# A change to a kernel

A Trainium2 kernel in raw Bass. Each change is traced through the code before it is run; then its result is given, and at the end why.

## The inputs

The reference program's inputs, by name, type and shape:

~~~text
x: float32 [10000, 128]
adj: float32 [10000, 10000]
L0_gnn_item_feat: float32 [10000, 128]
L0_gnn_W_item: float32 [128, 128]
L0_gnn_b_item: float32 [128]
L0_gnn_W_user: float32 [128, 128]
L0_gnn_b_user: float32 [128]
L1_gnn_W: float32 [128, 128]
L1_gnn_a: float32 [256, 1]
~~~

## The kernel

This version passes the check below. Parts that the changes do not touch are left out, as marked.

~~~python
from contextlib import ExitStack
import concourse.bass as bass
from concourse import mybir
ALU = mybir.AluOpType
ACT = mybir.ActivationFunctionType
F32 = mybir.dt.float32
U8 = mybir.dt.uint8
U32 = mybir.dt.uint32
AX_X = mybir.AxisListType.X
P = 128
D = 128
Q = 32
A = P // Q
IB = 512
TPB = IB // P
SB = 2 * IB
SPC = 8
LN_EPS = 1e-5
SLOPE = 0.2
F_CAP = 75.0
EMPTY = 1e-18
LOWEST = -3.0e38
def resnorm_two_graph_layers(nc, x, adj, item, w_item, b_item, w_user, b_user, w_att, a_att, out):
    N = x.shape[0]
    NB = N // IB
    TAIL = N - NB * IB
    TG = -(-TAIL // Q)
    TW = TG * Q
    STEPS = -(-N // P)
    WIN = STEPS * Q
    BASE = [0, WIN, 2 * WIN, N - WIN]
    DUP = 3 * WIN - BASE[3]
    NC = -(-STEPS // SPC)
    LS = STEPS - (NC - 1) * SPC
    NP = NB * IB + IB
    HC = NC // 2
    RAW = 5
    HG = IB // Q // 2
    PW = 2 * SPC * Q
    UPB = NC
    HALVES = 2 * NC
    NK = (NB + 1) // 2
    KW = IB + TAIL
    TZ = D + 2
    OD = D + 1
    SG = 4
    SGROUPS = -(-STEPS // SG)
    S1 = 64
    SPLIT = STEPS - 2 * SPC
    ITEM_GROUPS = [(0,), (1,), (2,)] + [(c, c + 1) for c in range(3, NC - 1, 2)] + [(NC - 1,)]
    WB = IB // 4
    assert NC % 2 == 0 and NB % 2 == 1 and UPB % RAW == 0 and 0 < DUP < P and TG > HG and NK == NC
    assert TAIL == 2 * P + 16 and S1 % SG == 0 and BASE[3] + S1 * Q <= NB * IB and BASE[3] + Q * Q <= (NB - 2) * IB
    def steps_of(c):
        return SPC if c < NC - 1 else LS
    with ExitStack() as ctx:
        def sb(name, shape, dt=F32):
            return ctx.enter_context(nc.sbuf_tensor(name, shape, dt))
        def sem(name):
            return ctx.enter_context(nc.semaphore(name))
        mask_dram = nc.dram_tensor("mask_scratch", [NB + 1, P, NC * WB], U32, kind="Internal").ap()
        x1_dram = nc.dram_tensor("x1_scratch", [NP, D], F32, kind="Internal").ap()
        t_dram = nc.dram_tensor("t_scratch", [1, NP], F32, kind="Internal").ap()
        s_dram = nc.dram_tensor("s_scratch", [1, NP], F32, kind="Internal").ap()
# ... lines 65 to 68 left out
        sums, quot, relu_p, exp_n, x1_in = (area_h[:, 2 * uw + i * SB:2 * uw + (i + 1) * SB] for i in range(5))
# ... lines 70 to 88 left out
        area_s = sb("area_s", [P, 4, IB])
        x_in = area_s[:, 0, :]
        x_t, yz = area_s[:, 1, :], area_s[:, 2, :]
        x1_rows = area_s[:, 3, :].rearrange("p (t d) -> p t d", d=D)
        o_out = area_s[:, 0:2, :].rearrange("p b (t d) -> p (b t) d", d=D)
# ... lines 94 to 97 left out
        ident = z_right[:, 0:P]
        ones = sb("ones", [P, P])
        drop_last = sb("drop_last", [P, P])
        w_in = sb("w_in", [P, 3, D])
        w_t = sb("w_t", [P, 3, D])
        a_cols = sb("a_cols", [P, 2])
# ... lines 104 to 111 left out
        empty_sums = sb("empty_sums", [P, 1])
        ts_col = sb("ts_col", [P, 2, TPB])
        ts_row = sb("ts_row", [2 * TPB, P])
        t_max = sb("t_max", [P, NB + 2])
        t_part = sb("t_part", [P, 1])
# ... lines 117 to 122 left out
        c_col = sb("c_col", [P, STEPS])
        den_inv = sb("den_inv", [P, 2 * TPB])
        stats = sb("stats", [P, 2 * TPB, 6])
        mv = sb("mv", [P, 2 * TPB, 2])
        std_o = sb("std_o", [P, 2 * TPB])
        rstd_o = sb("rstd_o", [P, 2 * TPB])
        mean_r = sb("mean_r", [P, 2 * TPB])
        banks = [ctx.enter_context(nc.psum_tensor(f"bank{i}", [P, IB], F32)) for i in range(8)]
        acc1 = banks[0:2]
        ps_z, ps_tst = banks[3:5], banks[5]
        item_banks = (banks[4:6], banks[2:4])
        h_banks = (banks[0:2], banks[6:8])
        ps_setup = banks[6:8]
        acc2 = (banks[0:2], banks[2:4])
        ps_out = banks[4:7]
        ps_top = banks[7]
        weights_loaded = sem("weights_loaded")
        constants_made = sem("constants_made")
        weights_turned = sem("weights_turned")
# ... lines 142 to 148 left out
        vectors_loaded = sem("vectors_loaded")
# ... lines 150 to 166 left out
        masks_stored = [sem("masks_stored0"), sem("masks_stored1")]
        x_loaded = sem("x_loaded")
        x_turned = sem("x_turned")
        relu_done = sem("relu_done")
        residual_added = sem("residual_added")
# ... lines 172 to 231 left out
        def blocks(eng, body):
            body(0, 0, IB, True)
            body(1, 1, IB, False)
            body(2, 0, IB, False)
            with eng.Fori(3, NB - 1, 2) as k:
                body(k, 1, IB, False)
                body(k + 1, 0, IB, False)
            body(NB, 1, TW, False)
        def super_blocks(eng, body):
            body(0, 0, SB, True)
            body(1, 1, SB, False)
            with eng.Fori(1, NK // 2 - 1) as half:
                body(2 * half, 0, SB, False)
                body(2 * half + 1, 1, SB, False)
            body(NK - 2, 0, SB, False)
            body(NK - 1, 1, KW, False)
        def is_first(k):
            return isinstance(k, int) and k == 0
        def tiles_of(width):
            return [(t, min(P, width - t * P)) for t in range(-(-width // P))]
        PARTS = [(0, IB // P), (IB // P, len(tiles_of(KW)))]
        def last_rows(n):
            return min(P, KW - n * P)
        def last_sums_at(t):
            return (ps_out[t // 2], (t % 2) * OD) if t < PARTS[0][1] else (ps_out[2], (t - PARTS[1][0]) * OD)
        def prob_of(k, b):
            late = isinstance(k, int) and k == NK - 1 and b >= SPLIT + SPC
            return prob_late[:, b - SPLIT - SPC, :] if late else prob[:, b % SPC, :]
        def load_adjacency(eng, k, u, width, quarters):
            pair, half, slot = u // 2, u % 2, u % RAW
            cols = PW if pair < HC - 1 else (SPC + LS) * Q
            if u >= RAW:
                v = u - RAW
                eng.wait_ge(half_turned, k * HALVES + 4 * (v // 2) + v % 2 + 3)
            elif not is_first(k):
                v = u + UPB - RAW
                eng.wait_ge(half_turned, (k - 1) * HALVES + 4 * (v // 2) + v % 2 + 3)
            for a in quarters:
                lo = BASE[a] + pair * PW
                if half == 0 or width == IB:
                    src = adj[bass.ds(k * IB + half * HG * Q, HG * Q), lo:lo + cols].rearrange("(g i) w -> i g w", i=Q)
                    dst = raw[a * Q:(a + 1) * Q, slot, :, 0:cols]
                else:
                    rows = TAIL - HG * Q
                    src = adj[N - rows:N, lo:lo + cols]
                    dst = raw[a * Q:a * Q + rows, slot, 0, 0:cols]
                eng.dma_start(dst, src).then_inc(adj_loaded[slot], 16)
        def load_items(eng, group, quarters):
            chunks = ITEM_GROUPS[group]
            n = steps_of(chunks[0])
            for a in quarters:
                lo = BASE[a] + chunks[0] * SPC * Q
                rows = item[lo:lo + len(chunks) * n * Q, :]
                home = h[a * Q:(a + 1) * Q, chunks[0] * SPC:chunks[0] * SPC + len(chunks) * n, :]
                if n == SPC:
                    rows = rows.rearrange("(c j s) d -> j c (s d)", c=len(chunks), j=Q)
                    home = home.rearrange("p (c s) d -> p c (s d)", c=len(chunks))
                else:
                    rows = rows.rearrange("(s j) d -> j s d", j=Q)
                eng.dma_start(home, rows).then_inc(item_loaded[group], 16)
        @block.sync
        def _(sp):
            sp.dma_start(w_in[:, 0, :], w_item).then_inc(w_item_loaded, 16)
            load_items(sp, 0, (0, 1))
            sp.dma_start(vectors[:, 0:D], b_item.rearrange("(a d) -> a d", a=1)).then_inc(vectors_loaded, 16)
            sp.dma_start(vectors[:, D:3 * D], a_att.rearrange("d a -> a d")).then_inc(vectors_loaded, 16)
            sp.dma_start(vectors[:, 3 * D:4 * D], b_user.rearrange("(a d) -> a d", a=1)).then_inc(vectors_loaded, 16)
            for group in range(1, len(ITEM_GROUPS)):
                load_items(sp, group, (0, 1))
            for u in range(RAW):
                load_adjacency(sp, 0, u, IB, (0, 1))
            for n, w in ((1, w_user), (2, w_att)):
                sp.dma_start(w_in[:, n, :], w).then_inc(weights_loaded, 16)
            sp.dma_start(x_in.rearrange("p (t d) -> p t d", d=D), x[0:IB, :].rearrange("(t p) d -> p t d", p=P)).then_inc(x_loaded, 16)
            def load_x(k, width):
                sp.wait_ge(x_turned, k)
                blocks_in = x_in.rearrange("p (b f) -> p b f", f=Q)
                for a in range(A):
                    cols = slice(a * Q, (a + 1) * Q)
                    if width == IB:
                        src = x[bass.ds(k * IB, IB), cols].rearrange("(b i) f -> i b f", i=Q)
                        sp.dma_start(blocks_in[a * Q:(a + 1) * Q, :, :], src).then_inc(x_loaded, 16)
                    else:
                        full = TAIL // Q
                        src = x[NB * IB:NB * IB + full * Q, cols].rearrange("(b i) f -> i b f", i=Q)
                        sp.dma_start(blocks_in[a * Q:(a + 1) * Q, 0:full, :], src).then_inc(x_loaded, 16)
                        rest = TAIL - full * Q
                        sp.dma_start(blocks_in[a * Q:a * Q + rest, full, :], x[N - rest:N, cols]).then_inc(x_loaded, 16)
            def block_loads(k, par, width, first):
                for u in range(UPB):
                    if first and u < RAW:
                        continue
                    if u == 0:
                        load_x(k, width)
                    load_adjacency(sp, k, u, width, (0, 1))
            blocks(sp, block_loads)
            def load_mask(k, par):
                for half in range(2):
                    src = mask_dram[bass.ds(2 * k + half, 1), :, :].rearrange("o p (c w) -> (o p) c w", w=WB)
                    sp.dma_start(packed_in[:, par, :, half * WB:(half + 1) * WB], src).then_inc(mask_loaded[par], 16)
            def load_x1(k):
                if not is_first(k):
                    sp.wait_ge(residual2_added, k)
                sp.dma_start(x1_in.rearrange("p (t d) -> p t d", d=D),
                             x1_dram[bass.ds(k * SB, SB), :].rearrange("(t p) d -> p t d", p=P)).then_inc(x1_loaded, 16)
            def load_t(part):
                for lo in ((0,) if part == 0 else (Q, 2 * Q)):
                    n = min(STEPS, lo + Q) - lo
                    for a in range(A):
                        src = t_dram[:, BASE[a] + lo * Q:BASE[a] + (lo + n) * Q].rearrange("o (s j) -> (o s) j", j=Q)
                        sp.dma_start(t_blocks[a * Q:a * Q + n, lo:lo + Q], src).then_inc(t_loaded[part], 16)
            def load_right(part):
                lo, hi = ((0, S1 // 2), (S1 // 2, S1), (S1, STEPS))[part]
                for a in range(A):
                    rows = x1_dram[BASE[a] + lo * Q:BASE[a] + hi * Q, :]
                    sp.dma_start(awh[a * Q:(a + 1) * Q, lo:hi, :], rows.rearrange("(s j) d -> j s d", j=Q)).then_inc(awh_loaded[part], 16)
            last = NB * HALVES
            sp.wait_ge(h_ready, NC)
# ... lines 350 to 367 left out
            sp.wait_ge(s_stored_dram, 16 * (NB + 1))
            sp.dma_start(f_row[:, SB:NP], s_dram[:, SB:NP].to_broadcast([P, NP - SB])).then_inc(s_loaded[1], 16)
            for half in range(2):
                sp.wait_ge(masks_stored[half], 16 * (NB + 1))
            def layer2(k, par, width, first):
                if not (isinstance(k, int) and k >= NK - 1):
                    if not (isinstance(k, int) and k >= NK - 2):
                        sp.wait_ge(mask_unpacked, (k + 1) * NC)
                        load_mask(k + 2, par)
                    load_x1(k + 1)
# ... lines 378 to 386 left out
        def _(pool):
            nc.gpsimd.memset(ones[:, :], 1.0).then_inc(constants_made, 1)
            nc.gpsimd.memset(ident, 0.0).then_inc(constants_made, 1)
            pool.wait_ge(constants_made, 2)
# ... lines 391 to 403 left out
                                    pattern=[[0, P]], channel_multiplier=1).then_inc(constants_made, 1)
            pool.wait_ge(constants_made, 6)
            nc.gpsimd.affine_select(out=drop_last[:, :], in_=drop_last[:, :], compare_op=ALU.not_equal, fill=0.0, base=2 - 2 * P,
                                    pattern=[[1, P]], channel_multiplier=1).then_inc(constants_made, 1)
            whole = DUP // Q
            pool.wait_ge(constants_made, 7)
            nc.gpsimd.memset(bit_inv[3 * Q:P, 0:whole], 0.0).then_inc(constants_made, 1)
            pool.wait_ge(constants_made, 8)
            nc.gpsimd.memset(bit_inv[3 * Q:3 * Q + DUP % Q, whole:whole + 1], 0.0).then_inc(constants_made, 1)
            pool.wait_ge(constants_made, 9)
            pool.wait_ge(h_ready, 1)
            nc.gpsimd.memset(h[3 * Q:P, 0:whole, :], 0.0).then_inc(h_cleared, 1)
            pool.wait_ge(h_cleared, 1)
            nc.gpsimd.memset(h[3 * Q:3 * Q + DUP % Q, whole:whole + 1, :], 0.0).then_inc(h_cleared, 1)
        @block.tensor
        def _(pe):
            def item_transposes(c):
                for group, chunks in enumerate(ITEM_GROUPS):
                    if c == chunks[0]:
                        pe.wait_ge(item_loaded[group], 16 * A)
                if c >= 2:
                    pe.wait_ge(item_turned_sb, c - 1)
                order = ident.rearrange("p (a g j) -> p g a j", a=A, j=Q // SPC) if steps_of(c) == SPC else ident
                for s in range(steps_of(c)):
                    to = item_banks[c % 2][s // 4][:, (s % 4) * P:(s % 4 + 1) * P]
                    mm = nc.tensor.transpose(to, h[:, c * SPC + s, :], order)
                mm.then_inc(item_turned, 1)
            def h_products(c):
                n = steps_of(c)
                pe.wait_ge(item_turned_sb, c + 1)
                if c >= 2:
                    pe.wait_ge(h_ready, c - 1)
                for s in range(n):
                    mm = nc.tensor.matmul(h_banks[c % 2][s // 4][:, (s % 4) * D:(s % 4 + 1) * D],
                                          item_t[:, c % 2, s * P:(s + 1) * P], w_t[:, 0, :], start=True, stop=True)
                mm.then_inc(h_product, 1)
            def keep_busy(bank, n):
                for _ in range(n):
                    nc.tensor.matmul(bank[:, 0:P], ones[:, :], ones[:, :], start=True, stop=True)
            pe.wait_ge(constants_made, 1)
            keep_busy(banks[1], 13)
            pe.wait_ge(constants_made, 3)
            pe.wait_ge(w_item_loaded, 16)
            nc.tensor.transpose(ps_setup[0][:, 0:D], w_in[:, 0, :], ident).then_inc(w_item_turned, 1)
            item_transposes(0)
            item_transposes(1)
            pe.wait_ge(vectors_loaded, 48)
            nc.tensor.matmul(ps_setup[1][:, 0:D], ones[0:1, :], vectors[0:1, 0:D], start=True, stop=True)
            for n, lo in enumerate((2 * D, D, 3 * D)):
                mm = nc.tensor.matmul(ps_setup[1][:, D + n:D + n + 1], vectors[0:1, lo:lo + D], ones[0:1, 0:1], start=True, stop=True)
            mm.then_inc(vectors_spread, 1)
            pe.wait_ge(w_item_turned_sb, 1)
            for c in range(NC):
                if 1 <= c < NC - 1:
                    item_transposes(c + 1)
                if c == 1:
                    pe.wait_ge(vectors_sb, 1)
                h_products(c)
            def weight_products(c):
                if c == 4:
                    pe.wait_ge(weights_loaded, 16 * 2)
                    for n in (1, 2):
                        mm = nc.tensor.transpose(banks[3 + n][:, 0:D], w_in[:, n, :], ident)
                    mm.then_inc(weights_turned, 1)
                if c == 5:
                    pe.wait_ge(x_loaded, 16)
                    for t in range(TPB):
                        mm = nc.tensor.transpose(banks[2][:, t * P:(t + 1) * P], x_in[:, t * D:(t + 1) * D], ident)
                    mm.then_inc(first_x_turned, 1)
                if c == 6:
                    pe.wait_ge(weights_turned_sb, 1)
                    nc.tensor.matmul(banks[3][:, 0:2], w_t[:, 2, :], a_cols[:, :], start=True, stop=True).then_inc(wa_product, 1)
                if c == 7:
                    pe.wait_ge(wa_sb, 1)
                    nc.tensor.matmul(ps_setup[0][:, 0:2], ones[:, :], w_ts[:, :], start=True, stop=True)
                    pe.wait_ge(constants_made, 7)
                    nc.tensor.matmul(ps_setup[1][:, 0:D], drop_last[:, :], w_in[:, 2, :], start=True, stop=True).then_inc(setup_products, 1)
            def z_rows(k, width):
                pe.wait_ge(residual_added, k + 1)
                if is_first(k):
                    pe.wait_ge(z_right_made, 1)
                else:
                    pe.wait_ge(x1_rows_ready, k)
                for t, m in tiles_of(width):
                    mm = nc.tensor.matmul(ps_z[t // 2][0:m, (t % 2) * TZ:(t % 2 + 1) * TZ], yz[:, t * P:t * P + m], z_right[:, :],
                                          start=True, stop=True)
                mm.then_inc(z_rows_ready, 1)
            def scores_back(k):
                pe.wait_ge(scores_made, k + 1)
                if not is_first(k):
                    pe.wait_ge(scores_sb, k)
                nc.tensor.transpose(ps_tst[0:2 * TPB, 0:P], ts_col[:, :, :].rearrange("p o t -> p (o t)"), ident).then_inc(scores_turned, 1)
            def contract(k, par, width, first):
                live = width if width == IB else TAIL
                for c in range(NC):
                    if first:
                        pe.wait_ge(h_ready, c + 1)
                        if c == 0:
                            pe.wait_ge(h_cleared, 2)
                    pe.wait_ge(half_turned, k * HALVES + 2 * c + 2)
                    if c == 0 and not (isinstance(k, int) and k < 2):
                        pe.wait_ge(relu_done, k - 1)
                    if c == (8 if first else 4):
                        pe.wait_ge(x_turned, k + 1)
                        if first:
                            pe.wait_ge(weights_turned_sb, 1)
                        nc.tensor.matmul(acc1[par][:, 0:live], w_t[:, 1, :], x_t[:, 0:live], start=False, stop=False)
                    for s in range(steps_of(c)):
                        mm = nc.tensor.matmul(acc1[par][:, 0:live], h[:, c * SPC + s, :],
                                              adj_t[:, c % 2, s * width:s * width + live],
                                              start=(c == 0 and s == 0), stop=(c == NC - 1 and s == LS - 1))
                    mm.then_inc(chunk_contracted, 1)
                    if first:
                        weight_products(c)
                    else:
                        if c == 2:
                            z_rows(k - 1, IB)
                        if c == 7:
                            scores_back(k - 1)
            blocks(pe, contract)
            z_rows(NB, TAIL)
            pe.wait_ge(top_partial, 1)
            nc.tensor.transpose(ps_top[0:1, 0:P], t_part[:, :], ident).then_inc(top_turned, 1)
            pe.wait_ge(top_found, 1)
            nc.tensor.matmul(ps_top[:, P:P + 1], ones[0:1, :], t_top[0:1, 0:1], start=True, stop=True).then_inc(top_broadcast, 1)
            scores_back(NB)
            def out_products(k, width):
                pe.wait_ge(sums_sb, 2 * (k + 1))
                if not is_first(k):
                    pe.wait_ge(exp_done, k)
                for t, m in tiles_of(width):
                    mm = nc.tensor.matmul(ps_out[t // 3][0:m, (t % 3) * OD:(t % 3 + 1) * OD], sums[:, t * P:t * P + m], w_fin[:, :],
                                          start=True, stop=True)
                mm.then_inc(out_product, 1)
            def layer2(k, par, width, first):
                if not (isinstance(k, int) and k < 2):
                    pe.wait_ge(sums_sb, 2 * (k - 1))
                for b in range(STEPS):
                    if first and b % SG == 0:
                        pe.wait_ge(right_ready, b // SG + 1)
                    pe.wait_ge(weights_made, k * STEPS + b + 1)
                    now = prob_of(k, b)
                    left = nc.tensor.matmul(acc2[par][0][:, 0:IB], awh[:, b, :], now[:, 0:IB], start=b == 0, stop=b == STEPS - 1)
                    if isinstance(k, int) and k == NK - 1 and b >= SPLIT:
                        if b == STEPS - 1:
                            left.then_inc(last_contracted, 1)
                        continue
                    nc.tensor.matmul(acc2[par][1][:, 0:width - IB], awh[:, b, :], now[:, IB:width],
                                     start=b == 0, stop=b == STEPS - 1).then_inc(step_contracted, 1)
                    if b == 6 and not first:
                        out_products(k - 1, SB)
                    if first and b == 40:
                        pe.wait_ge(x1_summed, NB + 1)
                        for t in range(TPB):
                            mm = nc.tensor.matmul(ps_top[:, 0:1], x1_acc[:, t * P:(t + 1) * P], ones[:, 0:1],
                                                  start=t == 0, stop=t == TPB - 1)
                        mm.then_inc(x1_sum_product, 1)
            super_blocks(pe, layer2)
            def last_products(part):
                pe.wait_ge(sums_sb, 2 * (NK - 1) + part + 1)
                for t in range(*PARTS[part]):
                    bank, at = last_sums_at(t)
                    mm = nc.tensor.matmul(bank[:, at:at + OD], sums[:, t * P:(t + 1) * P], w_fin[:, :], start=True, stop=True)
                mm.then_inc(last_product, 1)
            for b in range(SPLIT, STEPS):
                right = nc.tensor.matmul(acc2[1][1][:, 0:TAIL], awh[:, b, :], prob_of(NK - 1, b)[:, IB:KW], start=False, stop=b == STEPS - 1)
                if b == SPLIT + 2:
                    pe.wait_ge(exp_done, NK - 1)
                    last_products(0)
            right.then_inc(last_contracted, 1)
            last_products(1)
        @block.vector
        def _(dve):
            dve.wait_ge(w_item_turned, 1)
            nc.vector.tensor_copy(w_t[:, 0, :], ps_setup[0][:, 0:D]).then_inc(w_item_turned_sb, 1)
            dve.wait_ge(vectors_spread, 1)
            nc.vector.tensor_copy(a_cols[:, :], ps_setup[1][:, D:D + 2])
            nc.vector.tensor_copy(b_user_col[:, :], ps_setup[1][:, D + 2:D + 3])
            nc.vector.tensor_copy(b_item_row[:, :], ps_setup[1][:, 0:D]).then_inc(vectors_sb, 1)
            dve.wait_ge(vectors_sb, 1)
            def half_transposed(k, c, half, width):
                u = 2 * (c // 2) + half
                steps = steps_of(c)
                groups = HG if half == 0 or width == IB else TG - HG
                if c % 2 == 0:
                    dve.wait_ge(adj_loaded[u % RAW], (k * (UPB // RAW) + u // RAW + 1) * (16 * A))
                if half == 0 and not (is_first(k) and c < 2):
                    dve.wait_ge(chunk_contracted, k * NC + c - 1)
                    dve.wait_ge(mask_made, k * NC + c - 1)
                dst = adj_t[:, c % 2, 0:steps * width].rearrange("p (s g i) -> p s g i", s=steps, i=Q)[:, :, half * HG:half * HG + groups, :]
                src = raw[:, u % RAW, 0:groups, (c % 2) * SPC * Q:((c % 2) * SPC + steps) * Q].rearrange("p g (s i) -> p s g i", i=Q)
                nc.vector.transpose(dst, src).then_inc(half_turned, 1)
            def residual(k, width):
                dve.wait_ge(relu_done, k + 1)
                nc.vector.tensor_tensor(yz[:, 0:width], yz[:, 0:width], x_t[:, 0:width], ALU.add).then_inc(residual_added, 1)
            def x_transposed(k, width):
                if is_first(k):
                    dve.wait_ge(first_x_turned, 1)
                    nc.vector.tensor_copy(x_t, banks[2][:, :]).then_inc(x_turned, 1)
                    return
                dve.wait_ge(x_loaded, (1 if width == IB else 5) * 16 + 64 * k)
                dve.wait_ge(residual_added, k)
                nc.vector.transpose(x_t[:, 0:width], x_in[:, 0:width]).then_inc(x_turned, 1)
            def z_of(t):
                return ps_z[t // 2], (t % 2) * TZ
            def row_stats1(k, width):
                dve.wait_ge(z_rows_ready, k + 1)
                tiles = tiles_of(width)
                for t, m in tiles:
                    bank, at = z_of(t)
                    last = nc.vector.bn_stats(stats[0:m, t, :], bank[0:m, at:at + D])
                last.then_inc(norm1_stats, 1)
                dve.wait_ge(norm1_stats, k + 1)
                nc.vector.nop(nofuse=True)
                for t, m in tiles:
                    last = nc.vector.bn_aggr(mv[0:m, t, :], stats[0:m, t, :])
                last.then_inc(norm1_moments, 1)
            def scores(k, width):
                nt = len(tiles_of(width))
                dve.wait_ge(norm1_deviations, k + 1)
                nc.vector.reciprocal(rstd_o[:, 0:nt], std_o[:, 0:nt]).then_inc(norm1_reciprocals, 1)
                dve.wait_ge(norm1_reciprocals, k + 1)
                if not is_first(k):
                    dve.wait_ge(scores_turned, k)
                for q in range(-(-nt // 2)):
                    m = min(2, nt - 2 * q)
                    last = nc.vector.tensor_tensor(ts_col[:, :, 2 * q:2 * q + m].rearrange("p o t -> p t o"),
                                                   ps_z[q][:, 0:m * TZ].rearrange("p (t d) -> p t d", d=TZ)[:, :, D:TZ],
                                                   rstd_o[:, 2 * q:2 * q + m, None].to_broadcast([P, m, 2]), ALU.mult)
                last.then_inc(scores_made, 1)
                dve.wait_ge(scores_made, k + 1)
                if width == IB:
                    nc.vector.reduce_max(t_max[:, bass.ds(k, 1)], ts_col[:, 0, :], AX_X).then_inc(t_max_taken, 1)
                else:
                    nc.vector.reduce_max(t_max[:, NB:NB + 1], ts_col[:, 0, 0:2], AX_X)
                    nc.vector.tensor_copy(t_max[0:TAIL - 2 * P, NB + 1:NB + 2], ts_col[0:TAIL - 2 * P, 0, 2:3]).then_inc(t_max_taken, 1)
            def normed(k, width):
                if not is_first(k):
                    dve.wait_ge(x1_stored_dram, 16 * k)
                    dve.wait_ge(x1_summed, k)
                for t, m in tiles_of(width):
                    bank, at = z_of(t)
                    last = nc.vector.tensor_scalar(x1_rows[0:m, t, :], bank[0:m, at:at + D], mv[0:m, t, 0:1],
                                                   rstd_o[0:m, t:t + 1], ALU.subtract, ALU.mult)
                last.then_inc(x1_rows_ready, 1)
            def summed(k, width):
                dve.wait_ge(x1_rows_ready, k + 1)
                if width == IB:
                    nc.vector.tensor_tensor(x1_acc[:, :], x1_acc[:, :], x1_rows.rearrange("p t d -> p (t d)"), ALU.add).then_inc(x1_summed, 1)
                else:
                    dve.wait_ge(x1_summed, k)
                    nc.vector.tensor_tensor(x1_acc[:, 0:2 * D], x1_acc[:, 0:2 * D], x1_rows[:, 0:2, :].rearrange("p t d -> p (t d)"), ALU.add)
                    live = TAIL - 2 * P
                    nc.vector.tensor_tensor(x1_acc[0:live, 2 * D:3 * D], x1_acc[0:live, 2 * D:3 * D], x1_rows[0:live, 2, :], ALU.add).then_inc(x1_summed, 1)
            packs = packing[:, :].rearrange("p (s w) -> p s w", w=WB)
            def pack1(k, c, width):
                dve.wait_ge(mask_made, k * NC + c + 1)
                w = width // 4
                m = mask_out[:, c % 2, 0:SPC * width].bitcast(U32).rearrange("p (s w) -> p s w", s=SPC)
                nc.vector.scalar_tensor_tensor(out=packs[:, 0:4, 0:w], in0=m[:, 0:4, :], scalar=4, in1=m[:, 4:8, :],
                                               op0=ALU.logical_shift_left, op1=ALU.bitwise_or).then_inc(packed_to_4, 1)
            def pack2(k, c, width):
                dve.wait_ge(packed_to_4, k * NC + c + 1)
                w = width // 4
                nc.vector.scalar_tensor_tensor(out=packs[:, 4:6, 0:w], in0=packs[:, 0:2, 0:w], scalar=2, in1=packs[:, 2:4, 0:w],
                                               op0=ALU.logical_shift_left, op1=ALU.bitwise_or).then_inc(packed_to_2, 1)
            def pack3(k, c, width):
                dve.wait_ge(packed_to_2, k * NC + c + 1)
                if c % HC == 0 and not is_first(k):
                    dve.wait_ge(masks_stored[c // HC], 16 * k)
                w = width // 4
                at = (c % HC) * WB
                nc.vector.scalar_tensor_tensor(out=packed[:, c // HC, at:at + w], in0=packs[:, 4, 0:w], scalar=1,
                                               in1=packs[:, 5, 0:w], op0=ALU.logical_shift_left, op1=ALU.bitwise_or).then_inc(packed_to_1, 1)
            for c in range(NC):
# ... lines 679 to 684 left out
                for q in range(-(-n // 4)):
                    m = min(4, n - 4 * q)
                    last = nc.vector.tensor_tensor(h[:, c * SPC + 4 * q:c * SPC + 4 * q + m, :],
                                                   h_banks[c % 2][q][:, 0:m * D].rearrange("p (s d) -> p s d", d=D),
                                                   b_item_row[:, None, :].to_broadcast([P, m, D]), ALU.add)
                last.then_inc(h_ready, 1)
            def transposes(k, par, width, first):
                for c in range(NC):
# ... lines 693 to 704 left out
                    if first and c == 5:
                        dve.wait_ge(weights_turned, 1)
                        for n in (1, 2):
                            last = nc.vector.tensor_copy(w_t[:, n, :], banks[3 + n][:, 0:D])
                        last.then_inc(weights_turned_sb, 1)
                    if first and c == 7:
                        dve.wait_ge(wa_product, 1)
                        nc.vector.tensor_copy(w_ts[:, :], banks[3][:, 0:2]).then_inc(wa_sb, 1)
                    if first and c == 9:
                        dve.wait_ge(setup_products, 1)
# ... lines 715 to 730 left out
            blocks(dve, transposes)
            def unpack(k, par, width, c, steps=None):
                w = width // 4
                lo, hi = steps or (0, steps_of(c))
# ... lines 735 to 739 left out
                if not (is_first(k) and c < 2):
                    dve.wait_ge(weights_made, k * STEPS + ((c - 1) * SPC if c > 0 else -LS))
                done = nc.vector.tensor_tensor(unpacked[:, c % 2, lo:hi, 0:w], packed_in[:, par, c, None, 0:w].to_broadcast([P, n, w]),
                                               bit_of[:, lo:hi, None].to_broadcast([P, n, w]), ALU.bitwise_and)
                if hi == steps_of(c):
                    done.then_inc(mask_unpacked, 1)
# ... lines 746 to 757 left out
            nc.vector.tensor_scalar(shift[:, 2:3], top, -1.0, F_CAP / (1.0 - SLOPE), ALU.mult, ALU.add)
            nc.vector.tensor_scalar(shift[:, 0:1], top, -1.0, None, ALU.mult)
            nc.vector.tensor_scalar(shift[:, 1:2], top, 1.0 - SLOPE, None, ALU.mult).then_inc(shifts_made, 1)
            def capped(k):
                dve.wait_ge(s_loaded[0 if is_first(k) else 1], 16)
                mine = f_row[:, 0:SB] if is_first(k) else f_row[:, bass.ds(k * SB, SB)]
                nc.vector.tensor_scalar(mine, mine, shift[:, 2:3], None, ALU.min).then_inc(s_capped, 1)
            def ab_columns(part):
                lo, hi = (0, Q) if part == 0 else (Q, STEPS)
                dve.wait_ge(columns_made, part + 1)
                nc.vector.tensor_tensor(ab_col[:, lo:hi], a_col[:, lo:hi], bit_inv[:, lo:hi], ALU.mult).then_inc(ab_made, 1)
# ... lines 769 to 773 left out
            def empty_rows():
                dve.wait_ge(x1_sum_product, 1)
                nc.vector.tensor_scalar(not_last[:, :], ident[:, P - 1:P], -1.0, 1.0, ALU.mult, ALU.add).then_inc(empty_steps, 1)
                dve.wait_ge(empty_steps, 1)
                nc.vector.scalar_tensor_tensor(out=empty_part[:, :], in0=ps_top[:, 0:1], scalar=EMPTY / N, in1=not_last[:, :],
                                               op0=ALU.mult, op1=ALU.mult).then_inc(empty_steps, 1)
                dve.wait_ge(empty_steps, 2)
                nc.vector.scalar_tensor_tensor(out=empty_sums[:, :], in0=ident[:, P - 1:P], scalar=EMPTY, in1=empty_part[:, :],
                                               op0=ALU.mult, op1=ALU.add).then_inc(empty_made, 1)
            def denominators(bank, n):
                return bank[:, 0:n * OD].rearrange("p (t d) -> p t d", d=OD)[:, :, D:OD]
            def reciprocals_of(k, width):
                nt = len(tiles_of(width))
                dve.wait_ge(out_product, k + 1)
                for q in range(-(-nt // 3)):
                    m = min(3, nt - 3 * q)
                    last = nc.vector.reciprocal(den_inv[:, 3 * q:3 * q + m, None], denominators(ps_out[q], m))
                last.then_inc(reciprocals, 1)
            def row_stats2(k, width):
# ... lines 793 to 800 left out
                dve.wait_ge(residual2_added, k + 1)
                nc.vector.nop(nofuse=True)
                for t, m in tiles_of(width):
                    last = nc.vector.bn_stats(stats[0:m, t, :], quot[0:m, t * D:(t + 1) * D])
                last.then_inc(norm2_stats, 1)
                dve.wait_ge(norm2_stats, k + 1)
                nc.vector.nop(nofuse=True)
                for t, m in tiles_of(width):
                    last = nc.vector.bn_aggr(mv[0:m, t, :], stats[0:m, t, :])
                last.then_inc(norm2_moments, 1)
            def scales2(k, width):
                nt = len(tiles_of(width))
                dve.wait_ge(norm2_deviations, k + 1)
                nc.vector.reciprocal(rstd_o[:, 0:nt], std_o[:, 0:nt]).then_inc(norm2_steps, 1)
                dve.wait_ge(norm2_steps, 2 * k + 1)
                nc.vector.scalar_tensor_tensor(out=mean_r[:, 0:nt], in0=mv[:, 0:nt, 0:1].rearrange("p t o -> p (t o)"), scalar=-1.0,
                                               in1=rstd_o[:, 0:nt], op0=ALU.mult, op1=ALU.mult).then_inc(norm2_steps, 1)
# ... lines 818 to 867 left out
            def last_part(part):
                lo, hi = PARTS[part]
                n, mine, order = hi - lo, slice(lo * D, hi * D), range(lo, hi)
                per_bank = 2 if part == 0 else n
                dve.wait_ge(last_product, part + 1)
                for t in range(lo, hi, per_bank):
                    done = nc.vector.reciprocal(den_inv[:, t:t + per_bank, None], denominators(last_sums_at(t)[0], per_bank))
                done.then_inc(last_reciprocal, 1)
                dve.wait_ge(last_reciprocal, part + 1)
                nc.vector.nop(nofuse=True)
                for t in range(lo, hi, per_bank):
                    sums_in = last_sums_at(t)[0][:, 0:per_bank * OD].rearrange("p (t d) -> p t d", d=OD)[:, :, 0:D]
                    done = nc.vector.tensor_tensor(relu_p[:, t * D:(t + per_bank) * D].rearrange("p (t d) -> p t d", d=D), sums_in,
                                                   den_inv[:, t:t + per_bank, None].to_broadcast([P, per_bank, D]), ALU.mult)
                done.then_inc(last_quotient, 1)
                dve.wait_ge(last_quotient, part + 1)
# ... lines 884 to 891 left out
                dve.wait_ge(last_residual, part + 1)
                nc.vector.nop(nofuse=True)
                for t in order:
                    m = last_rows(t)
                    done = nc.vector.bn_stats(stats[0:m, t, :], quot[0:m, t * D:(t + 1) * D])
                done.then_inc(last_stats, 1)
                dve.wait_ge(last_stats, part + 1)
                nc.vector.nop(nofuse=True)
                for t in order:
                    m = last_rows(t)
                    done = nc.vector.bn_aggr(mv[0:m, t, :], stats[0:m, t, :])
                done.then_inc(norm2_moments, 1)
                dve.wait_ge(norm2_deviations, NK + part)
                nc.vector.reciprocal(rstd_o[:, lo:hi], std_o[:, lo:hi]).then_inc(norm2_steps, 1)
                dve.wait_ge(norm2_steps, 2 * (NK - 1 + part) + 1)
                nc.vector.scalar_tensor_tensor(out=mean_r[:, lo:hi], in0=mv[:, lo:hi, 0:1].rearrange("p t o -> p (t o)"), scalar=-1.0,
                                               in1=rstd_o[:, lo:hi], op0=ALU.mult, op1=ALU.mult).then_inc(norm2_steps, 1)
                dve.wait_ge(norm2_steps, 2 * (NK - 1 + part) + 2)
                dve.wait_ge(rows_stored, 32 * (NK - 1))
                nc.vector.nop(nofuse=True)
                for t in order if part == 0 else (lo, lo + 2):
                    m = last_rows(t)
                    done = nc.vector.tensor_scalar(o_out[0:m, t, :], quot[0:m, t * D:(t + 1) * D], rstd_o[0:m, t:t + 1], mean_r[0:m, t:t + 1],
                                                   ALU.mult, ALU.add)
                    if part == 1 or t == hi - 1:
                        done.then_inc(last_rows_dve, 1)
            last_part(0)
            last_part(1)
        @block.scalar
        def _(act):
            load_items(act, 0, (2, 3))
            act.wait_ge(constants_made, 1)
            nc.scalar.copy(table_warm[:, 0:1], ones[:, 0:1])
            for group in range(1, len(ITEM_GROUPS)):
                load_items(act, group, (2, 3))
            for c in range(NC):
                act.wait_ge(item_turned, c + 1)
                if c in (2, 4, 6):
                    load_adjacency(act, 0, (c - 2) // 2, IB, (2, 3))
                if c >= 2:
                    act.wait_ge(h_product, c - 1)
                n = steps_of(c)
                turned = item_t[:, c % 2, 0:n * P].rearrange("p (q s) -> p s q" if n == SPC else "p (s q) -> p s q", s=n)
                for q in range(-(-n // 4)):
                    m = min(4, n - 4 * q)
                    last = nc.scalar.copy(turned[:, 4 * q:4 * q + m, :], item_banks[c % 2][q][:, 0:m * P].rearrange("p (s q) -> p s q", s=m))
                last.then_inc(item_turned_sb, 1)
            for u in range(3, RAW):
                load_adjacency(act, 0, u, IB, (2, 3))
            def mask_chunk(k, c, width):
                act.wait_ge(half_turned, k * HALVES + 2 * c + 2)
                if not (is_first(k) and c < 2):
                    act.wait_ge(packed_to_4, k * NC + c - 1)
                w = steps_of(c) * width
                nc.scalar.activation(mask_out[:, c % 2, 0:w], adj_t[:, c % 2, 0:w], ACT.Sign).then_inc(mask_made, 1)
            def store_masks(k, half):
                act.wait_ge(packed_to_1, k * NC + (half + 1) * HC)
                act.dma_start(mask_dram[bass.ds(k, 1), :, half * HC * WB:(half + 1) * HC * WB].rearrange("o p w -> (o p) w"),
                              packed[:, half, :]).then_inc(masks_stored[half], 16)
            def loads_ahead(k, c, nxt):
                for u in (c + RAW - 1, c + RAW):
                    if u < UPB:
                        load_adjacency(act, k, u, IB if nxt else TW, (2, 3))
                    elif nxt:
                        load_adjacency(act, k + 1, u - UPB, nxt, (2, 3))
            def relu(k, par, width):
                act.wait_ge(chunk_contracted, NC * (k + 1))
                if not is_first(k):
                    act.wait_ge(z_rows_ready, k)
                nc.scalar.activation(yz[:, 0:width], acc1[par][:, 0:width], ACT.Relu, bias=b_user_col[:, 0:1]).then_inc(relu_done, 1)
            def deviations(k, width):
                nt = len(tiles_of(width))
                act.wait_ge(norm1_moments, k + 1)
                if not is_first(k):
                    act.wait_ge(norm1_reciprocals, k)
                nc.scalar.activation(std_o[:, 0:nt], mv[:, 0:nt, 1:2].rearrange("p t o -> p (t o)"), ACT.Sqrt,
                                     bias=eps_col[:, 0:1]).then_inc(norm1_deviations, 1)
            def x1_stored(k):
                act.wait_ge(x1_rows_ready, k + 1)
                act.dma_start(x1_dram[bass.ds(k * IB, IB), :].rearrange("(t p) d -> p t d", p=P), x1_rows).then_inc(x1_stored_dram, 16)
            def scores_out(k):
                act.wait_ge(scores_turned, k + 1)
                if not is_first(k):
                    act.wait_ge(t_stored_dram, 16 * k)
                    act.wait_ge(s_stored_dram, 16 * k)
                nc.scalar.copy(ts_row[:, :], ps_tst[0:2 * TPB, 0:P]).then_inc(scores_sb, 1)
                act.wait_ge(scores_sb, k + 1)
                act.dma_start(t_dram[:, bass.ds(k * IB, IB)].rearrange("o (t p) -> (o t) p", p=P), ts_row[0:TPB, :]).then_inc(t_stored_dram, 16)
                act.dma_start(s_dram[:, bass.ds(k * IB, IB)].rearrange("o (t p) -> (o t) p", p=P), ts_row[TPB:2 * TPB, :]).then_inc(s_stored_dram, 16)
            def layer1(k, par, width, first, nxt=IB):
                for c in range(NC):
# ... lines 983 to 998 left out
                    if isinstance(k, int) and k == NB and c == 7:
                        act.wait_ge(half_turned, k * HALVES + 2 * 8)
                        act.wait_ge(s_stored_dram, 16 * (NB - 2))
                        act.dma_start(f_row[:, 0:SB], s_dram[:, 0:SB].to_broadcast([P, SB])).then_inc(s_loaded[0], 16)
            layer1(0, 0, IB, True)
            layer1(1, 1, IB, False)
            layer1(2, 0, IB, False)
# ... lines 1006 to 1014 left out
            def columns(part):
                lo, hi = (0, Q) if part == 0 else (Q, STEPS)
                act.wait_ge(t_cols_made, part + 1)
                t = t_cols[:, lo:hi]
                nc.scalar.activation(a_col[:, lo:hi], t, ACT.Exp, bias=shift[:, 0:1])
                nc.scalar.activation(c_col[:, lo:hi], t, ACT.Exp, bias=shift[:, 1:2], scale=-(1.0 - SLOPE)).then_inc(columns_made, 1)
            def f_part(k):
                act.wait_ge(s_capped, k + 1)
                mine = f_row[:, 0:SB] if is_first(k) else f_row[:, bass.ds(k * SB, SB)]
                nc.scalar.activation(mine, mine, ACT.Exp, bias=shift[:, 1:2], scale=1.0 - SLOPE).then_inc(f_ready, 1)
            def right_factors(lo, hi):
                for g in range(lo // SG, -(-hi // SG)):
                    n = min(hi, (g + 1) * SG)
                    for b in range(g * SG, n):
                        nc.scalar.activation(awh[:, b, 0:D - 1], awh[:, b, 0:D - 1], ACT.Copy, scale=ab_col[:, b:b + 1])
                    nc.scalar.copy(awh[:, g * SG:n, D - 1:D], ab_col[:, g * SG:n, None]).then_inc(right_ready, 1)
            act.wait_ge(shifts_made, 1)
            columns(0)
# ... lines 1033 to 1046 left out
            def layer2(k, par, width, first):
# ... lines 1048 to 1062 left out
                for t, m in tiles_of(width):
                    mine, sums_in = slice(t * D, (t + 1) * D), ps_out[t // 3][0:m, (t % 3) * OD:(t % 3) * OD + D]
                    nc.scalar.activation(relu_p[0:m, mine], sums_in, ACT.Relu, scale=den_inv[0:m, t:t + 1])
                for t, m in tiles_of(width):
                    mine, sums_in = slice(t * D, (t + 1) * D), ps_out[t // 3][0:m, (t % 3) * OD:(t % 3) * OD + D]
                    last = nc.scalar.activation(exp_n[0:m, mine], sums_in, ACT.Exp, scale=den_inv[0:m, t:t + 1])
                last.then_inc(exp_done, 1)
# ... lines 1070 to 1081 left out
                act.wait_ge(rows_ready, k + 1)
                rows = out[bass.ds(k * SB, SB), :].rearrange("(t p) d -> p t d", p=P)
                for t in (0, TPB):
                    act.dma_start(rows[:, t:t + TPB, :], o_out[:, t:t + TPB, :]).then_inc(rows_stored, 16)
                if not (isinstance(k, int) and k >= NK - 2):
                    f_part(k + 2)
# ... lines 1088 to 1090 left out
            def last_part(part):
                lo, hi = PARTS[part]
                mine, width = slice(lo * D, hi * D), IB if part == 0 else TAIL
                nc.scalar.activation(table_warm[:, 1:2], eps_col[:, :], ACT.Exp)
                act.wait_ge(last_contracted, part + 1)
# ... lines 1096 to 1117 left out
_INS = ['x', 'adj', 'L0_gnn_item_feat', 'L0_gnn_W_item', 'L0_gnn_b_item', 'L0_gnn_W_user', 'L0_gnn_b_user', 'L1_gnn_W', 'L1_gnn_a']
def kernel(**inputs):
# ... lines 1120 to 1125 left out
    for name in _INS:
        a = _np.ascontiguousarray(inputs[name])
        arrays[f"in_{name}_dram"] = a
        args.append(nc.dram_tensor(f"in_{name}_dram", a.shape, _mybir.dt.from_np(a.dtype), kind="ExternalInput").ap())
    out = nc.dram_tensor("out_0_dram", inputs['x'].shape, _mybir.dt.float32, kind="ExternalOutput").ap()
# ... lines 1131 to 1134 left out
~~~

## The check

Each version is built for the chip and then run in the instruction-level simulator with its race detector on. The run must end, and the outputs must be finite and agree with the reference within bounds. A version can fail by a data race, a semaphore race, a deadlock, NaN or inf, wrong values, a read of memory that it has not written, or a refusal by the build. The simulator fills memory that was never written with NaN and refuses most reads of bytes that still belong to an earlier tile.

## Change 1, to the kernel above

~~~diff
--- before.py
+++ after.py
@@ -300,9 +300,8 @@
                 load_items(sp, group, (0, 1))
             for u in range(RAW):
                 load_adjacency(sp, 0, u, IB, (0, 1))
-            for n, w in ((1, w_user), (2, w_att)):
-                sp.dma_start(w_in[:, n, :], w).then_inc(weights_loaded, 16)
-            sp.dma_start(x_in.rearrange("p (t d) -> p t d", d=D), x[0:IB, :].rearrange("(t p) d -> p t d", p=P)).then_inc(x_loaded, 16)
+            sp.dma_start(w_in[:, 1, :], w_user).then_inc(weights_loaded, 16)
+            sp.dma_start(x_in, x[0:IB, :].rearrange("(p t) d -> p (t d)", t=TPB)).then_inc(x_loaded, 16)
             def load_x(k, width):
                 sp.wait_ge(x_turned, k)
                 blocks_in = x_in.rearrange("p (b f) -> p b f", f=Q)
@@ -441,7 +440,11 @@
                 for _ in range(n):
                     nc.tensor.matmul(bank[:, 0:P], ones[:, :], ones[:, :], start=True, stop=True)
             pe.wait_ge(constants_made, 1)
-            keep_busy(banks[1], 13)
+            for a in range(A):
+                rows = slice(a * Q, (a + 1) * Q)
+                nc.tensor.matmul((banks[0], banks[1], banks[6], banks[7])[a][:, 0:2 * P], ones[rows, :],
+                                 ones[rows, None, :].to_broadcast([Q, 2, P]), start=True, stop=True, tile_position=(a * Q, 0))
+            keep_busy(banks[1], 6)
             pe.wait_ge(constants_made, 3)
             pe.wait_ge(w_item_loaded, 16)
             nc.tensor.transpose(ps_setup[0][:, 0:D], w_in[:, 0, :], ident).then_inc(w_item_turned, 1)
@@ -521,12 +524,15 @@
                         if c == 7:
                             scores_back(k - 1)
             blocks(pe, contract)
+            keep_busy(ps_out[2], 4)
             z_rows(NB, TAIL)
+            keep_busy(ps_out[2], 10)
             pe.wait_ge(top_partial, 1)
             nc.tensor.transpose(ps_top[0:1, 0:P], t_part[:, :], ident).then_inc(top_turned, 1)
             pe.wait_ge(top_found, 1)
             nc.tensor.matmul(ps_top[:, P:P + 1], ones[0:1, :], t_top[0:1, 0:1], start=True, stop=True).then_inc(top_broadcast, 1)
             scores_back(NB)
+            keep_busy(ps_out[2], 15)
             def out_products(k, width):
                 pe.wait_ge(sums_sb, 2 * (k + 1))
                 if not is_first(k):
@@ -599,7 +605,8 @@
             def x_transposed(k, width):
                 if is_first(k):
                     dve.wait_ge(first_x_turned, 1)
-                    nc.vector.tensor_copy(x_t, banks[2][:, :]).then_inc(x_turned, 1)
+                    nc.vector.tensor_copy(x_t.rearrange("p (i t) -> p i t", t=TPB),
+                                      banks[2][:, :].rearrange("p (t i) -> p i t", t=TPB)).then_inc(x_turned, 1)
                     return
                 dve.wait_ge(x_loaded, (1 if width == IB else 5) * 16 + 64 * k)
                 dve.wait_ge(residual_added, k)
@@ -938,6 +945,7 @@
                 last.then_inc(item_turned_sb, 1)
             for u in range(3, RAW):
                 load_adjacency(act, 0, u, IB, (2, 3))
+            act.dma_start(w_in[:, 2, :], w_att).then_inc(weights_loaded, 16)
             def mask_chunk(k, c, width):
                 act.wait_ge(half_turned, k * HALVES + 2 * c + 2)
                 if not (is_first(k) and c < 2):
~~~

### Trace

1. The hunks, in order.
 - sync: the loop loading `w_user` and `w_att` becomes one `w_user` load into `w_in[:, 1, :]` (`weights_loaded`). The load of x block 0 into `x_in` changes layout from "(t p) d -> p t d" to "(p t) d -> p (t d)" (`x_loaded`).
 - tensor, opening: 13 warm-up matmuls on `banks[1]` become four matmuls with `tile_position=(a * Q, 0)` into banks 0, 1, 6, 7, columns 0:256, plus 6 on `banks[1]`.
 - tensor, after `blocks(pe, contract)`: three `keep_busy(ps_out[2], ...)` runs of 4, 10 and 15, writing `banks[6][:, 0:128]`.
 - vector: the first copy into `x_t` is permuted between `banks[2]` and `x_t`.
 - scalar: the `w_att` load into `w_in[:, 2, :]` is issued after the item loop (`weights_loaded`).

2. Layout of x block 0. The source view has IB = 512 rows and TPB = 4, so partition p takes rows 4p..4p+3: `x_in[p, t*128 + d] = x[4p+t, d]`. Both sides are [128, 512], and t (stride 128) merges with d (stride 1). Partition 0 holds rows 0..3, partition 64 holds 256..259, partition 127 holds 508..511.
 PE then runs `transpose(banks[2][:, t * P:(t + 1) * P], x_in[:, t * D:(t + 1) * D], ident)`, so `banks[2][d, t*128+i] = x[4i+t, d]`.
 The new copy reads "p (t i) -> p i t", element (i, t) at t*128+i, and writes "p (i t) -> p i t", element (i, t) at 4i+t. Hence `x_t[d, 4i+t] = x[4i+t, d]`. Trips: (0,0) moves column 0 to 0; (64,1) moves column 192 to 257, row 257; (127,3) moves 511 to 511. Column n of `x_t` is row n of x, as before, and that agrees with `acc1` columns and the residual.

3. Legality of that copy. One PSUM input, fp32, 4-byte aligned, written to SBUF; dim 0 steps one row on both sides. The strided PSUM read costs speed only. The wait `first_x_turned, 1` still comes from the last of the four transposes, and `x_turned` is still incremented once.

4. Do the `x_loaded` counts still fit? Block 0 still adds 16, and PE waits 16 at c == 5. For block 1 `load_x` adds four DMAs, 64, and `x_transposed` waits 16 + 64 = 80. At k = NB the five DMAs give 80 + 64·NB, again equal to the wait. The next write of `x_in` sits behind `sp.wait_ge(x_turned, k)` with k = 1, after the first copy, which follows the transposes that read `x_in`. Ordered.

5. `w_att` on the scalar queue. Could the two loads meet a wait too early? The only printed wait is `pe.wait_ge(weights_loaded, 16 * 2)` at c == 4; two DMAs give exactly 32 whichever lands first, so 32 means both are complete. The Trainium skill warns that partial counts of a shared DMA semaphore say nothing about which transfer landed; here the wait is for the full total, so no third increment can stand in.
 Readers of `w_in[:, 2, :]`: the transpose at c == 4 and the `drop_last` product at c == 7, both after that wait in PE order. No printed line writes those bytes earlier.

6. Can the move deadlock? The scalar engine reaches the new line after `for c in range(NC)` of item copies, which wait on `item_turned` and `h_product`. PE issues all `item_transposes` and `h_products` before `blocks(pe, contract)`, hence before c == 4, and `h_products` waits on `item_turned_sb` and `h_ready`, none of which need weights. The `load_adjacency` calls for u = 3, 4 have u < RAW and k = 0, so they wait for nothing. No cycle.

7. Row-tiled warm-ups. For a = 0..3, `ones[rows, :]` is 32 × 128, the moving operand is 32 × (2·128) = 256 columns, and the output is [128, 256] fp32, 1 KiB of one bank. Tile rows 0, 32, 64, 96 match the operands' start partitions, and the output starts at partition 0, matching column 0.
 Do concurrent row tiles collide? The Trainium skill's PSUM page says different row tiles may not access one bank at the same time; the banks are 0, 1, 6, 7, four distinct ones.
 Operands: `ones` is complete at `constants_made` 1, the first memset on the Pool queue, and the wait stands before the loop. A zero-step broadcast of the middle dim is a plain free-dim step. The keyword `tile_position` and its checks are the builder's; nothing printed contradicts the values.

8. Is `keep_busy(banks[1], 6)` after the a = 1 tile a second row tile into bank 1? It is a 128-row matmul, so it also occupies row group 1, which the a = 1 tile uses; and matmuls complete in program order. The same relation holds for `ps_setup[0]` (bank 6) after a = 2, and for bank 7 after a = 3, where K = 1 products in row group 0 follow only after full-array transposes. Banks 0 and 1 are next written by `h_products(0)`. No other engine touches these four banks before a PE semaphore that comes later in PE order: `w_item_turned`, `vectors_spread`, `h_product`. All later writers use start=True, and columns read are those they wrote. Stale ones are not read.

9. `keep_busy(ps_out[2], ...)`. `ps_out = banks[4:7]`, so index 2 is bank 6. Who else has it then? `ps_z` is banks 3, 4; `ps_tst` bank 5; `ps_top` bank 7; `acc1` banks 0, 1; `acc2` banks 0..3. Bank 6 earlier served `ps_setup[0]` and `h_banks[1][0]`.
 Could a vector read of `ps_setup[0][:, 0:2]` be pending? The reads after `setup_products` are partly left out, but PE waits `z_right_made` in `z_rows(0)` and then many `half_turned` values of later blocks, issued on the in-order vector queue after block 0. The h additions precede `h_ready`, on which `contract` at k = 0 waited through NC.

10. After the 15 warm-ups, bank 6 is next written by `out_products(0)` in PE order: t = 6, 7 at columns 0:129 and 129:258, start=True, overwriting the 128 columns of 128.0. Readers wait for `out_product`. The last block's `last_sums_at` also writes with start=True. The warm-ups carry no semaphore and no wait, so counts such as `top_turned` or `scores_turned` are unaffected.

11. Weighing. No buffer grows. The riskiest access is the permuted block 0, closed by the matched "(p t)" load and "p (t i) -> p i t" copy; next is the row-tiled warm-up, closed by four distinct banks and matching start partitions. The remaining doubt is the builder's treatment of `tile_position` and unprinted lines. The forecast is a pass.

Verdict before the run: it passes the check (chance of passing: 88 in 100).

### Result

The version failed with a data race.

~~~text
PsumBankConflict: PSUM bank conflict (core 0): PE WRITE(bank7) and the earlier PE WRITE(bank7) both use PSUM bank 7, partitions 0-31, and nothing orders them: the earlier instruction is PE instruction #4 and engine PE is only synchronized with PE instructions through #0. PSUM collision: two Tensor Engine matmuls from different row tiles (stationary operands at SBUF partitions 96 and 0, tiling mode 32x128) write the same PSUM bank quadrant (partitions 0-127 and 0-127) without ordering. The PE array runs different row tiles of one tiling mode concurrently; on trn2 this is NRT error 1004 (PSUM_COLLISION) at 4 or more fp32 columns per matmul and silently wrong sums at 1-2 columns.
Prior Instruction I-709 :  PE Matmult out=[dt.float32@bank7_set:[[512, 128], [1, 256]]] in=[dt.float32@ones_set+12288:[[128, 32], [0, 2], [1, 128]], dt.float32@ones_set+12288:[[128, 32], [1, 128]]] start_tensor_calc=True stop_tensor_calc=True tile_size=(32, 128) tile_position=(96, 0) 
Current Instruction I-738 :  PE Matmult wait:S[vectors_loaded]>=48 out=[dt.float32@bank7_set:[[512, 128], [1, 128]]] in=[dt.float32@area_p_set+2048:[[5120, 1], [1, 128]], dt.float32@ones_set:[[128, 1], [1, 128]]] start_tensor_calc=True stop_tensor_calc=True tile_size=(32, 128) tile_position=(0, 0) 
~~~

## Trying a fix

Both writes in the message are PE's, on bank 7. The earlier one is the new a = 3 warm-up: `ones[rows, :]` starts at partition 96, tile (96, 0). The current one waits for `vectors_loaded` 48: `ones[0:1, :]` times `vectors[0:1, 0:D]` into `ps_setup[1]`, K = 1, tile (0, 0). Both run in mode 32x128. `ps_setup = banks[6:8]` makes them share bank 7, and PE's known completion of its own instructions ends at #0, before #4; the full-array transposes between supply no such edge. The bank tuple of the change set this off. The repair chosen keeps foreign row tiles off bank 7. Giving it to a = 0 puts every printed 32-row product there on row tile 0, `ps_top`'s included, and adds no wait. Banks 0, 1 and 6 otherwise receive only 128-row products.

~~~diff
--- before.py
+++ after.py
@@ -443,5 +443,5 @@
             for a in range(A):
                 rows = slice(a * Q, (a + 1) * Q)
-                nc.tensor.matmul((banks[0], banks[1], banks[6], banks[7])[a][:, 0:2 * P], ones[rows, :],
+                nc.tensor.matmul((banks[7], banks[1], banks[6], banks[0])[a][:, 0:2 * P], ones[rows, :],
                                  ones[rows, None, :].to_broadcast([Q, 2, P]), start=True, stop=True, tile_position=(a * Q, 0))
             keep_busy(banks[1], 6)
~~~

Bank 7 now sees row tile 0 from the warm-up and from the K = 1 products, so no two row tiles of mode 32x128 meet there. Bank 0 takes the tile at 96, and its later printed writers use all 128 rows. The run reported nothing for the comparable full-array writes to banks 1 and 6 after their tiles. No count or space changes. The remaining risk is a later fault that this one hid, in the late warm-ups or the permuted copy. Chance of passing: 90 in 100.

The patched version passed the check.

The run confirms that moving the row-96 warm-up off bank 7 ends the conflict, and no second fault shows; the patched version was not run on a chip. The patch cures the fault: every row-tiled product printed for bank 7 starts at row 0. It adds no wait and gives up no part of the change, since the four warm-ups keep four distinct banks. The late warm-ups and the permuted copy passed together with it.

## Why change 1 failed

The Trainium skill's PSUM page leaves row tiles on one bank to software and measured error 1004. Before the change the warm-ups were full-array on `banks[1]`, so bank 7 saw row tile 0 alone. Overlap on a chip is doubtful, given the work and DMA wait between, but in-order completion does not exclude it: the tensor-engine page shows row tiles that overlap and still complete in order.

The trace in hindsight. Step 8 went wrong. It named the pair, "bank 7 after a = 3, where K = 1 products in row group 0 follow only after full-array transposes", and closed it by program order. The waits that PE passes before that product are on `constants_made`, `w_item_loaded`, `item_loaded` and `vectors_loaded`, and none of them awaits a PE instruction.

Step 7 tested only the four new matmuls against each other, and step 11 called four distinct banks the closing line, which leaves out the later writers. The patched version still has four distinct banks; what differs is which row tile gets bank 7.

Step 8 also says that all later writers use start=True; the `w_t[:, 1, :]` matmul into `acc1` has start=False, though a start=True matmul precedes it on that bank. Start flags order nothing in any case. Step 4 miscounts the tail of x, without effect on the result: both tail DMAs stand inside `for a in range(A)`, so `load_x` issues eight at k = NB, not five, and 16 + 64·(NB − 1) + 128 gives the awaited 80 + 64·NB.

To carry over. When a row-tiled matmul is added, list every TensorE write, earlier or later, to the same PSUM bank and quadrant from a different row tile of the same tiling mode, such as a one-row `ones[0:1, :]` product. Do not let program order or full-array matmuls between them close the pair; look for a wait that covers the earlier tile, move one of the two to another bank, or give the bank to the same row tile.
